# A change to a kernel

A Trainium2 kernel in raw Bass. Each change is traced through the code before it is run; then its result is given, and at the end why.

## The inputs

The reference program's inputs, by name, type and shape:

~~~text
x: float32 [64, 64, 512]
itok_B_0_7: int32 [64]
itok_B_0_6: int32 [64]
L0_cond_weights: float32 [8, 64, 64]
L0_ffn_w_gate_up: float32 [4096, 512]
L0_ffn_w_proj: float32 [512, 2048]
L1_cond_W: float32 [512, 512]
L1_cond_A: float32 [8, 16, 512]
L1_cond_Bm: float32 [8, 512, 16]
L1_cond_scalings: float32 [8]
L1_ffn_router_w: float32 [4096, 512]
L1_ffn_router_b: float32 [4096]
L1_ffn_expert_w: float32 [8, 512, 512]
L1_ffn_expert_b: float32 [8, 512]
~~~

## The kernel

This version passes the check below. Parts that the changes do not touch are left out, as marked.

~~~python
from contextlib import ExitStack
import concourse.bass as bass
from concourse import mybir
F32 = mybir.dt.float32
F32R = mybir.dt.float32r
BF16 = mybir.dt.bfloat16
I32 = mybir.dt.int32
U16 = mybir.dt.uint16
ALU = mybir.AluOpType
ACT = mybir.ActivationFunctionType
AX = mybir.AxisListType
P = 128
D = 512
DC = D // P
NB_SAMPLES = 64
C = 64
T = NB_SAMPLES * C
BLK = 512
SUB = BLK // P
NBLK = T // BLK
SPB = BLK // C
HID = 4 * D
HC = HID // P
GROUP = 64
E = 8
RANK = 16
NT = T // P
PT = 8
KT = 12
KD = 2
EPS = 1.1920928955078125e-07
SCALE_FLOOR = 1.0011717677116394e-08
UW = 2 * D
STEP = [128.0, 32.0, 8.0, 2.0]
UNITS = [u for j in range(HC) for u in ([("up", j), ("down", j // 2)] if j % 2 == 0 else [("up", j)])]
NU = len(UNITS)
def units_of(j):
    return [k for k, u in enumerate(UNITS) if u == ("up", j) or (j % 2 == 0 and u == ("down", j // 2))]
FRONT_AT = {1: ("t0",), 2: ("t1",), 3: ("xa",), 5: ("h0",), 7: ("h1",)}
RING = 6
AHEAD = 2
GU_ORDER = []
FIRST = ["q0", "q1", "mix0@0", "mix1@0", "q2"]
PAIRS = HC // 2
def quant_of(h):
    return [3 * h + 3, 3 * h + 4, 3 * h + 5] if h < PAIRS - 1 else []
# ... lines 47 to 62 left out
SECOND = ["ss"] + [f"gu{_j}" for _j in range(HC - AHEAD, HC)] + ["t0", "t1", "xa", "h0", "h1"]
GU_ORDER += [(1, _j) for _j in range(HC - AHEAD, HC)]
REST = ["mix0", "mix1", "ss"]
# ... lines 66 to 68 left out
TAIL = ["ss", "t0", "t1", "xa", "h0", "h1"]
KEPT = list(range(HC - RING, HC - 1))
SECOND_ORDER = KEPT + list(range(HC - RING)) + [HC - 1]
def second_slot(p):
    if p == HC - 1:
        return (HC - 1) % RING
    return KEPT[p % len(KEPT)] % RING
def second_ring(p):
    return 1 if p == HC - 1 else p % 4
def second_freed(p):
    if p < 2:
        return HC - 1 + p
    return HC + (HC - 2 if p == HC - 1 else p - 3)
def use(i, name):
    if isinstance(i, int):
        if i < 2 and f"{name}@{i}" in FIRST:
            n = FIRST.index(f"{name}@{i}")
        elif i == 0:
            n = FIRST.index(name)
        elif i == 1:
            n = len(FIRST) + SECOND.index(name)
        elif i == NBLK:
            n = len(FIRST) + len(SECOND) + (NBLK - 2) * len(REST) + TAIL.index(name)
        else:
            n = len(FIRST) + len(SECOND) + (i - 2) * len(REST) + REST.index(name)
        return n, n
    base = len(FIRST) + len(SECOND) - 2 * len(REST) + REST.index(name)
    return i * len(REST) + base, base
def gu_count(i, j):
    return GU_ORDER.index((i, j)) if isinstance(i, int) and i < 2 else i * HC + j
def first_block(i):
    return isinstance(i, int) and i == 0
assert len(REST) % 2 == 0 and len(FIRST) % 2 == 0 and len(SECOND) % 2 == 0
def build(nc, x, idx7, idx6, cond_w, w_ffn, WcT, AT, Bt, scal, rwT, rb, ewT, eb, out):
    h_dram = nc.dram_tensor("h_scratch", (NT, P, DC, 2, P), F32, kind="Internal").ap()
    lead_dram = nc.dram_tensor("lead_scratch", (NT, P, D), F32, kind="Internal").ap()
    code_dram = nc.dram_tensor("code_scratch", (NT, P, 4 * D), BF16, kind="Internal").ap()
    hid_dram = nc.dram_tensor("hid_scratch", (HC - RING, P, BLK), F32, kind="Internal").ap()
    x1_dram = nc.dram_tensor("x1_scratch", (T, D), F32, kind="Internal").ap()
    root = ExitStack()
    with root:
        def sb(name, shape, dt, ctx=root):
            return ctx.enter_context(nc.sbuf_tensor(name, shape, dt))
        def pb(name, shape, ctx=root, dt=F32):
            return ctx.enter_context(nc.psum_tensor(name, shape, dt))
        def sem(name):
            return root.enter_context(nc.semaphore(name))
        ident = sb("ident", [P, P], F32)
        pa = ExitStack()
        wgu = sb("wgu", [P, DC, 2 * HID], F32R, pa)
        wpj = sb("wpj", [P, HC, D], F32R, pa)
        y_hi = sb("y_hi", [P, DC, BLK], F32R, pa)
        y_lo = sb("y_lo", [P, DC, BLK], F32R, pa)
        x_mix = sb("x_mix", [P, SUB, D], F32, pa)
        gate = sb("gate", [P, 2, BLK], F32, pa)
        hid = sb("hid", [P, 2, BLK], F32, pa)
        hid_hi = sb("hid_hi", [P, 2, BLK], F32R, pa)
        hid_lo = sb("hid_lo", [P, 2, BLK], F32R, pa)
        mixw = sb("mixw", [P, SUB, P], F32, pa)
        mixw1 = sb("mixw1", [P, SUB, P], F32, pa)
        hid1 = sb("hid1", [P, RING, BLK], F32, pa)
        group_mean = sb("group_mean", [P, P], BF16, pa)
        py = ExitStack()
        y1_hi = sb("y1_hi", [P, DC, BLK], F32R, py)
        y1_lo = sb("y1_lo", [P, DC, BLK], F32R, py)
        py.close()
        wc_hi = sb("wc_hi", [P, DC, D], F32R, pa)
        wc_lo = sb("wc_lo", [P, DC, D], F32R, pa)
        a_hi = sb("a_hi", [P, DC, P], F32R, pa)
        a_lo = sb("a_lo", [P, DC, P], F32R, pa)
        b_hi = sb("b_hi", [P, D], F32R, pa)
        b_lo = sb("b_lo", [P, D], F32R, pa)
        x_res = sb("x_res", [P, SUB, D], F32, pa)
        sq = sb("sq", [P, BLK], F32, pa)
        sumsq = sb("sumsq", [P, BLK], F32, pa)
        ones_col = sb("ones_col", [P, 1], F32, pa)
        var = sb("var", [P, SUB], F32, pa)
        inv = sb("inv", [P, SUB], F32, pa)
        minus_half = sb("minus_half", [P, SUB], F32, pa)
        subject_i = sb("subject_i", [1, NB_SAMPLES], I32, pa)
        idx_i = sb("idx_i", [P, NB_SAMPLES], I32, pa)
        adapter_i = sb("adapter_i", [P, 1], I32, pa)
        adapter_f = sb("adapter_f", [P, 1], F32, pa)
        scal_sb = sb("scal_sb", [P, 1], F32, pa)
        lmask = sb("lmask", [P, NB_SAMPLES], F32, pa)
        pq = ExitStack()
        q_raw = sb("q_raw", [P, 3, UW], F32, pq)
        q_mag = sb("q_mag", [P, 3, UW], BF16, pq)
        q_sign = sb("q_sign", [P, 3, UW], BF16, pq)
        q_scale = sb("q_scale", [P, UW], BF16, pq)
        q_gap = sb("q_gap", [P, UW], BF16, pq)
        q_res = sb("q_res", [P, 2, UW], BF16, pq)
        pq.close()
        x1t_hi = sb("x1t_hi", [P, DC, BLK], F32R, pa)
        x1t_lo = sb("x1t_lo", [P, DC, BLK], F32R, pa)
        xa = sb("xa", [P, BLK], F32, pa)
        xa_hi = sb("xa_hi", [P, BLK], F32R, pa)
        xa_lo = sb("xa_lo", [P, BLK], F32R, pa)
        ht = sb("ht", [P, 2, 2, BLK], F32R, pa)
        slot = [pb(f"slot{s}", [P, 2, BLK], pa) for s in range(2)]
        pj = [pb(f"pj{s}", [P, D], pa) for s in range(SUB)]
        pa.close()
        pbc = ExitStack()
        raw_stack = ExitStack()
        rraw = sb("rraw", [P, E, DC, D], F32, raw_stack)
        raw_stack.close()
        rw_lo = sb("rw_lo", [P, E, DC, D], F32R, pbc)
        rw_hi = sb("rw_hi", [P, E, DC, D], F32R, pbc)
        hb = sb("hb", [P, 2, DC, 2, P], F32R, pbc)
        p2 = ExitStack()
        HO = D // 2
        p4 = ExitStack()
        eb_sb = sb("eb_sb", [P, E, D], F32, p4)
        p4.close()
        bias_sb = sb("bias_sb", [P, 2, E, HO], F32, p2)
        wts = sb("wts", [P, 2, 2, D], F32, p2)
# ... lines 185 to 190 left out
        L = sb("L", [P, 2, E, HO], F32, p2)
        p3 = ExitStack()
        acc = sb("acc", [P, 2, D], F32, p3)
        xin = sb("xin", [P, 2, D], F32, p3)
        res = sb("res", [P, 2, D], F32, p3)
        p3.close()
        top4 = sb("top4", [P, 4, HO], F32, p2)
        low4 = sb("low4", [P, 4, HO], F32, p2)
# ... lines 199 to 205 left out
        plane = [pb(f"plane{s}", [P, 2, HO], p2) for s in range(4)]
        p2.close()
        p3 = ExitStack()
        ex = [pb(f"ex{s}", [P, D], p3) for s in range(E)]
        p3.close()
        pbc.close()
        pe3 = ExitStack()
        eraw = sb("eraw", [P, E, DC, D], F32, pe3)
        pe3.close()
        ew_lo = sb("ew_lo", [P, E, DC, D], F32R, pe3)
        ew_hi = sb("ew_hi", [P, E, DC, D], F32R, pe3)
        pe3.close()
        raw_small = sem("raw_small")
        small_in = sem("small_in")
        consts = sem("consts")
        dconst = sem("dconst")
        lm = sem("lm")
        ident_ready = sem("ident_ready")
        w_hi_ready = sem("w_hi_ready")
        w_lo_ready = sem("w_lo_ready")
        subject_in = sem("subject_in")
        xmix_in = sem("xmix_in")
# ... lines 228 to 231 left out
        mixw1_in = sem("mixw1_in")
        hid1_out = [sem(f"hid1_out{s}") for s in range(RING)]
        hid1_in = [sem(f"hid1_in{s}") for s in range(RING)]
        qraw_in = [sem(f"qraw_in{b}") for b in range(3)]
        filled = sem("filled")
# ... lines 237 to 289 left out
        A_USES = len(FIRST) + len(SECOND) + (NBLK - 2) * len(REST) + len(TAIL)
        def l1_use(l, name):
            return use(l + 1, name)
        def act_halves(i, k):
            if isinstance(i, int) and i == 0:
                return k
            return 2 + (i - 1) * 6 + k
        def l1_halves(l, k):
            if isinstance(l, int) and l == NBLK - 1:
                return 2 + (NBLK - 1) * 6 + k
            return act_halves(l + 1, 2 + k)
        XB = x.rearrange("(i s p) t -> i p s t", s=SUB, p=P)
        X1B = x1_dram.rearrange("(i s p) t -> i p s t", s=SUB, p=P)
        HB = h_dram.rearrange("(i s) p c v k -> i c v p s k", s=SUB)
        HT = h_dram.rearrange("n p c v k -> n p (c v k)")
        OT = out.rearrange("(n p) d -> n p d", p=P)
        X1T = x1_dram.rearrange("(n p) d -> n p d", p=P)
        def split_slot(i, j):
            if isinstance(i, int) and i == 1:
                r = second_ring(j)
                hi, lo = (hid_hi, hid_lo) if r < 2 else (y_hi, y_lo)
                return hi[:, r % 2, :], lo[:, r % 2, :]
            return hid_hi[:, j % 2, :], hid_lo[:, j % 2, :]
        def one(ap, i):
            if isinstance(i, int):
                return ap[i]
            names = " ".join("abcdef"[:len(ap.shape) - 1])
            return ap[bass.ds(i, 1)].rearrange(f"z {names} -> (z a) {names[2:]}"
                                               .replace("(z a)", "(z a)"))
        @block.sync
        def _(sp):
            def gather_mix(i, w, done, samples=range(SPB)):
                for q in samples:
                    v = sp.value_load(subject_i[0:1, bass.ds(i * SPB + q, 1)], min_val=0, max_val=E - 1)
                    r = (q % 2) * C
                    sp.dma_start(w[r:r + C, q // 2, r:r + C],
                                 cond_w[bass.ds(v * C, C), :]).then_inc(done, 16)
            def load_h(n, u):
                sp.dma_start(hb[:, u, :, :, :].bitcast(F32).rearrange("p c v k -> p (c v k)"), one(HT, n)).then_inc(hb_in[u], 16)
            def keep_hid(j):
                sp.wait_ge(drained, use(1, f"gu{j}")[0] + 1)
                sp.dma_start(hid_dram[j], hid1[:, j % RING, :]).then_inc(hid1_out[j % RING], 16)
            def fetch_hid(r):
                p = len(KEPT) + r
                sp.wait_ge(hid1_out[r % RING], 16 * (r // RING + 1))
                sp.wait_ge(lo_ready, HC + r + 1)
                sp.wait_ge(sq_ready, HC + r + 1)
                sp.dma_start(hid1[:, second_slot(p), :], hid_dram[r]).then_inc(hid1_in[second_slot(p)], 16)
            sp.dma_start(subject_i[:, :], idx7).then_inc(subject_in, 16)
            sp.wait_ge(dconst, 2)
            sp.wait_ge(subject_in, 16)
            gather_mix(0, mixw, mixw_in, range(SPB // 2))
            def load_raw(k):
                sp.wait_ge(q_in, 2 * (k - 2))
                sp.dma_start(q_raw[:, k % 3, :], w_ffn[k]).then_inc(qraw_in[k % 3], 16)
            sp.dma_start(x_res[:, :, :], one(XB, 1)).then_inc(xmix1_in, 16)
            gather_mix(1, mixw1, mixw1_in, range(3))
            load_raw(3)
            load_raw(4)
            gather_mix(1, mixw1, mixw1_in, range(3, SPB))
            sp.dma_start(hid1[:, RING - 2, :].rearrange("p (c n) -> p c n", c=DC),
                         AT.rearrange("(c p) n -> p c n", p=P)).then_inc(raw_small, 16)
            sp.dma_start(hid1[:, RING - 1, :], Bt).then_inc(raw_small, 16)
            sp.dma_start(idx_i[:, :], idx6).then_inc(small_in, 16)
            sp.dma_start(scal_sb[:, :], scal).then_inc(small_in, 16)
            for k in range(5, NU):
                load_raw(k)
                if k == 9:
                    sp.wait_ge(drained, use(1, "mix1")[0] + 1)
                    sp.dma_start(x_mix[:, :, :], WcT.rearrange("(c p) n -> p c n", p=P)).then_inc(raw_small, 16)
                    sp.dma_start(x_res[:, :, :], one(XB, 0)).then_inc(xres_in, 16)
                for j in range(HC - RING):
                    if k == units_of(j + RING)[0]:
                        keep_hid(j)
            for r in range(5):
                fetch_hid(r)
            sp.wait_ge(w_lo_ready, 3)
            sp.dma_start(x_mix[:, :, :], one(XB, 2)).then_inc(xmix_in, 16)
            gather_mix(2, mixw, mixw_in)
            for r in range(5, HC - RING):
                fetch_hid(r)
            with sp.Fori(3, NBLK) as i:
                mixed = sp.snap(use(i - 1, "mix1")[0] + 1)
                sp.wait_ge(drained, mixed)
                sp.dma_start(x_mix[:, :, :], one(XB, i)).then_inc(xmix_in, 16)
                gather_mix(i, mixw, mixw_in)
            sp.wait_ge(drained, use(NBLK - 1, "mix1")[0] + 1)
            sp.dma_start(bias_sb[:, :, :, :], rb).then_inc(braw_in, 16)
            sp.wait_ge(drained, use(NBLK - 1, f"gu{HC - 1}")[0] + 1)
            for e in range(E):
                sp.dma_start(rraw[:, e, :, :].rearrange("p c o -> p (c o)"), rwT[e]).then_inc(rraw_in[e], 16)
                if e == 1:
                    sp.wait_ge(proj_done, NBLK * HC)
                    load_h(0, 0)
            load_h(1, 1)
            sp.wait_ge(h_stored, 128 * NBLK)
            def spill_lead(n, u):
                sp.dma_start(one(lead_dram, n), lead[:, u, :]).then_inc(lead_out[u], 16)
            def spill_half(n, s):
                sp.dma_start(one(code_dram, n)[:, s * (2 * D):(s + 1) * (2 * D)],
                             half_code[:, s, :, :].bitcast(BF16).rearrange("p q n -> p (q n)")).then_inc(half_out[s], 16)
            def load_lead(n, u):
                sp.dma_start(lead_in[:, u, :], one(lead_dram, n)).then_inc(spill_in[u], 16)
            def load_halves(n):
                sp.dma_start(half_in[:, :, :, :].bitcast(BF16).rearrange("p s q n -> p (s q n)"), one(code_dram, n)).then_inc(half_in_done, 16)
            def spill(n, u, first, both, second):
                sp.wait_ge(joined, first)
                spill_half(n, 0)
                sp.wait_ge(lead_ready, both)
                spill_lead(n, u)
                sp.wait_ge(joined, second)
                spill_half(n, 1)
# ... lines 402 to 411 left out
            def tiles(m):
                left = [sp.snap(m * (2 * PT) + (u + 1) * PT) for u in range(2)]
                marks = [[sp.snap(m * 4 + (2 * u + k)) for k in (1, 2, 2)] for u in range(2)]
                for u in range(2):
                    sp.wait_ge(plane_filled, left[u])
                    load_h(m * 2 + (2 + u), u)
                    spill(m * 2 + u, u, *marks[u])
# ... lines 419 to 441 left out
            def ahead(n, u, wait):
                sp.wait_ge(exp_step, wait)
                sp.dma_start(xin[:, u, :], one(X1T, n + 2)).then_inc(x1_in[u], 16)
            def ahead_choices(n, u, wait, ready):
                sp.wait_ge(decoded, ready)
                load_halves(n + 3)
                sp.wait_ge(summed, wait)
                load_lead(n + 3, 1 - u)
# ... lines 450 to 459 left out
                sp.wait_ge(lead_out[u], 16 * (NT // 2))
                sp.wait_ge(half_out[u], 16 * NT)
            for n in range(NT - 4, NT - 2):
                ahead(n, n % 2, n * E + 1)
                if n + 3 < NT:
                    ahead_choices(n, n % 2, (n + 2) * E, n + 3)
            for u in range(2):
                sp.wait_ge(out_done[u], 16 * (NT // 2))
        @block.gpsimd
        def _(pool):
            pool.wait_ge(dconst, 1)
            pool.wait_ge(subject_in, 16)
            for q in range(SPB // 2, SPB):
                v = pool.value_load(subject_i[0:1, q:q + 1], min_val=0, max_val=E - 1)
                r = (q % 2) * C
                pool.dma_start(mixw[r:r + C, q // 2, r:r + C], cond_w[bass.ds(v * C, C), :]).then_inc(mixw0_in, 16)
            nc.gpsimd.iota(adapter_i[:, :], pattern=[[0, 1]], base=0, channel_multiplier=1).then_inc(consts, 1)
            nc.gpsimd.memset(ident[:, :], 0.0).then_inc(ident_ready, 1)
            pool.wait_ge(ident_ready, 1)
            nc.gpsimd.affine_select(out=ident[:, :], in_=ident[:, :], compare_op=ALU.not_equal, fill=1.0,
                                    base=0, pattern=[[-1, P]], channel_multiplier=1).then_inc(ident_ready, 1)
            nc.gpsimd.memset(minus_half[:, :], -0.5).then_inc(ident_ready, 1)
            pool.wait_ge(ident_ready, 3)
            def power(i):
                pool.wait_ge(drained, use(i + 1, "ss")[0] + 1)
                if not (isinstance(i, int) and i == 0):
                    pool.wait_ge(x1_ready, i * SUB)
                nc.gpsimd.tensor_tensor(inv[:, :], var[:, :], minus_half[:, :], ALU.pow).then_inc(inv_ready, 1)
            power(0)
            with pool.Fori(1, NBLK - 1) as i:
                power(i)
            power(NBLK - 1)
        @block.scalar
        def _(act):
            def small_weights():
                act.wait_ge(raw_small, 32)
                nc.scalar.activation(a_hi[:, :, :], hid1[:, RING - 2, :].rearrange("p (c n) -> p c n", c=DC), ACT.Copy).then_inc(w_hi_ready, 1)
                nc.scalar.activation(b_hi[:, :], hid1[:, RING - 1, :], ACT.Copy).then_inc(w_hi_ready, 1)
            def linear_weights():
                act.wait_ge(raw_small, 48)
                act.wait_ge(filled, use(1, f"gu{HC - 1}")[0] + 1)
                nc.scalar.activation(wc_hi[:, :, :], x_mix[:, :, :], ACT.Copy).then_inc(w_hi_ready, 1)
            def mix(i):
                y = y1_hi if isinstance(i, int) and i == 1 else y_hi
                for u in range(2):
                    n, s = use(i, f"mix{u}")
                    act.wait_ge(filled, n + 1)
                    nc.scalar.activation(y[:, 2 * u:2 * u + 2, :], slot[s % 2][:, :, :], ACT.Copy)\
                        .then_inc(act_half, 1)
            def quant_in(k):
                act.wait_ge(qraw_in[k % 3], 16 * (k // 3 + 1))
                if k >= 3:
                    act.wait_ge(q_done, k - 2)
                nc.scalar.activation(q_mag[:, k % 3, :], q_raw[:, k % 3, :], ACT.Abs).then_inc(q_in, 1)
                nc.scalar.activation(q_sign[:, k % 3, :], q_raw[:, k % 3, :], ACT.Sign).then_inc(q_in, 1)
            def quant_mean(k):
                n, s = use(0, f"q{k}")
                act.wait_ge(filled, n + 1)
                act.wait_ge(q_step, 4 * (k - 1) + 1)
                nc.scalar.activation(q_scale[:, :], slot[s % 2][:, :, :].rearrange("p a n -> p (a n)"), ACT.Copy).then_inc(mean_ready, 1)
            def quant_out(k):
                act.wait_ge(q_done, k + 1)
                what, j = UNITS[k]
                if what == "up":
                    nc.scalar.activation(wgu[:, :, 2 * j * P:(2 * j + 2) * P],
                                         q_res[:, k % 2, :].rearrange("p (c k) -> p c k", c=DC), ACT.Copy).then_inc(w_done, 1)
                else:
                    nc.scalar.activation(wpj[:, 2 * j:2 * j + 2, :],
                                         q_res[:, k % 2, :].rearrange("p (c k) -> p c k", c=2), ACT.Copy).then_inc(w_done, 1)
            def silu(i, j):
                n, s = use(i, f"gu{j}")
                act.wait_ge(filled, n + 1)
                if isinstance(i, int) and i < 2:
                    k = gu_count(i, j)
                    if k >= 2:
                        act.wait_ge(drained, use(GU_ORDER[k - 2][0], f"gu{GU_ORDER[k - 2][1]}")[0] + 1)
                else:
                    k = j
                    act.wait_ge(drained, (use(i, f"gu{j - 2}")[0] if j >= 2 else use(i, "mix0")[0]) + 1)
                nc.scalar.activation(gate[:, k % 2, :], slot[s % 2][:, 0, :], ACT.Silu).then_inc(gate_ready, 1)
            def high(i, j, h):
                if isinstance(i, int) and i == 1:
                    if j in (2, 3):
                        act.wait_ge(filled, use(0, f"gu{HC - 1}")[0] + 1)
                    else:
                        act.wait_ge(proj_done, second_freed(j))
                elif not (first_block(i) and j < 2):
                    act.wait_ge(proj_done, i * HC + (j - 1))
                nc.scalar.activation(split_slot(i, j)[0], h, ACT.Copy).then_inc(hi_ready, 1)
            def square(i, j, h):
                if first_block(i) and j == 0:
                    act.wait_ge(table_in, 1)
                else:
                    act.wait_ge(ss_ready, i * HC + j)
                nc.scalar.activation(sq[:, :], h, ACT.Square).then_inc(sq_ready, 1)
            def high_and_square(i, j, h):
                high(i, j, h)
                square(i, j, h)
            hid_square = square
            def hidden(i, j, square=True):
                act.wait_ge(drained, use(i, f"gu{j}")[0] + 1)
                high(i, j, hid[:, j % 2, :])
                if square:
                    hid_square(i, j, hid[:, j % 2, :])
            def second_hidden(p):
                j = SECOND_ORDER[p]
                if j in KEPT or j == HC - 1:
                    act.wait_ge(drained, use(1, f"gu{j}")[0] + 1)
                else:
                    act.wait_ge(hid1_in[second_slot(p)], 16 * (j // len(KEPT) + 1))
                high_and_square(1, p, hid1[:, second_slot(p), :])
            def turn(l, u):
                n, s = l1_use(l, f"t{u}")
                act.wait_ge(filled, n + 1)
                nc.scalar.activation(x1t_hi[:, 2 * u:2 * u + 2, :], slot[s % 2][:, :, :], ACT.Copy).then_inc(act_half, 1)
                if u == 1 and not (isinstance(l, int) and l == NBLK - 1):
                    act.wait_ge(x1_stored, (l + 1) * 16)
                    act.dma_start(x_res[:, :, :], one(XB, l + 1)).then_inc(xres_in, 16)
            def adapt(l):
                act.wait_ge(xa_masked, l + 1)
                nc.scalar.activation(xa_hi[:, :], xa[:, :], ACT.Copy).then_inc(xa_hi_ready, 1)
            def copy_h(l, u):
                n, s = l1_use(l, f"h{u}")
                act.wait_ge(filled, n + 1)
                if u == 1:
                    act.wait_ge(h_stored, l * 128 + 64)
                nc.scalar.activation(ht[:, :, 0, :], slot[s % 2][:, :, :], ACT.Copy).then_inc(act_half, 1)
            def send_h(l, u):
                n, s = l1_use(l, f"h{u}")
# ... lines 589 to 595 left out
            def store_h(l, u):
                copy_h(l, u)
                send_h(l, u)
            def store_x1(i):
                act.wait_ge(x1_ready, (i + 1) * SUB)
                act.dma_start(one(X1B, i), x_res[:, :, :]).then_inc(x1_stored, 16)
# ... lines 602 to 605 left out
            act.wait_ge(dconst, 3)
            nc.scalar.activation(sq[:, 0:1], ones_col[:, :], ACT.Silu).then_inc(table_in, 1)
            quant_in(0)
            quant_in(1)
            quant_out(0)
            mix(0)
            quant_in(2)
            quant_in(3)
            for h in range(PAIRS):
                j = 2 * h
                more = h < PAIRS - 1
                if more:
                    quant_in(3 * h + 4)
                silu(0, j)
                quant_out(3 * h + 1)
                if h:
                    silu(1, j - 2)
                quant_out(3 * h + 2)
                act.wait_ge(drained, use(0, f"gu{j}")[0] + 1)
                square(0, j, hid[:, j % 2, :])
                if more:
                    quant_mean(3 * h + 4)
                    quant_in(3 * h + 5)
                silu(0, j + 1)
                high(0, j, hid[:, j % 2, :])
                if more:
                    quant_out(3 * h + 3)
                act.wait_ge(drained, use(0, f"gu{j + 1}")[0] + 1)
                square(0, j + 1, hid[:, (j + 1) % 2, :])
                high(0, j + 1, hid[:, (j + 1) % 2, :])
                if h:
                    silu(1, j - 1)
                else:
                    mix(1)
                if h < PAIRS - 2:
                    quant_in(3 * h + 6)
                if h == 0:
                    small_weights()
            second_hidden(0)
            silu(1, HC - 2)
            for p in range(1, 4):
                second_hidden(p)
            silu(1, HC - 1)
            store_x1(0)
            linear_weights()
            for p in range(4, HC):
                second_hidden(p)
                if p in (5, 6):
                    turn(0, p - 5)
                if p == 8:
                    adapt(0)
                if p == 10:
                    store_h(0, 0)
                if p == 13:
                    store_h(0, 1)
            act.wait_ge(h_stored, 128)
            with act.Fori(2, NBLK) as i:
                mix(i)
                for j in range(HC):
                    silu(i, j)
                    if j == 0:
                        store_x1(i - 1)
                    hidden(i, j)
                    if j in (1, 2):
                        turn(i - 1, j - 1)
                    if j == 3:
                        adapt(i - 1)
                    if j == 5:
                        store_h(i - 1, 0)
                    if j == 7:
                        store_h(i - 1, 1)
                act.wait_ge(h_stored, i * 128)
            def split_router(e):
                act.wait_ge(rraw_in[e], 16)
                nc.scalar.activation(rw_hi[:, e, :, :], rraw[:, e, :, :], ACT.Copy).then_inc(rhi, 1)
            def seed(s, b):
                nc.scalar.activation(plane[b][:, :, :], bias_sb[:, s, 2 * b:2 * b + 2, :], ACT.Copy).then_inc(seeded, 1)
            act.wait_ge(proj_done, NBLK * HC)
            split_router(0)
            split_router(1)
            store_x1(NBLK - 1)
# ... lines 687 to 703 left out
            def evacuate(n, s, planes=range(4)):
                for b in planes:
                    act.wait_ge(plane_filled, n * PT + (4 * s + b + 1))
                    nc.scalar.activation(L[:, s, 2 * b:2 * b + 2, :], plane[b][:, :, :], ACT.Copy).then_inc(evac, 1)
                    if not (isinstance(n, int) and n == NT - 1 and s == 1):
                        act.wait_ge(evac, n * PT + (4 * s + b + 1))
                        seed(1 - s, b)
# ... lines 711 to 721 left out
            def router(n, u):
                evacuate(n, 0)
                if not (isinstance(n, int) and n == 0):
                    stand(n - 1, 1)
                evacuate(n, 1)
                stand(n, 0)
            def weigh(n, u, trip):
                act.wait_ge(spill_in[u], trip * 16 + 16)
                if not (isinstance(n, int) and n < 2):
                    act.wait_ge(summed, n * E - E)
                nc.scalar.activation(wts[:, u, 0, :], lead_in[:, u, :], ACT.Sigmoid).then_inc(w_ready, 1)
                nc.scalar.activation(wts[:, u, 1, :], lead_in[:, u, :], ACT.Sigmoid, scale=-1.0).then_inc(w_ready, 1)
# ... lines 734 to 748 left out
            def split_expert(e):
                act.wait_ge(eraw_in[e], 16)
                nc.scalar.activation(ew_hi[:, e, :, :], eraw[:, e, :, :], ACT.Copy).then_inc(ehi, 1)
            evacuate(NT - 1, 0)
            stand(NT - 2, 1)
# ... lines 754 to 762 left out
            def store(n, u):
                if isinstance(n, int) and n == 0:
                    act.wait_ge(bias_step, E)
                act.wait_ge(exp_step, n * E + E)
                act.dma_start(one(OT, n), res[:, u, :]).then_inc(out_done[u], 16)
            def load_h(n, u):
                act.dma_start(hb[:, u, :, :, :].bitcast(F32).rearrange("p c v k -> p (c v k)"), one(HT, n)).then_inc(hb_in[u], 16)
            def seed_expert(n, e):
                act.wait_ge(exp_step, n * E + (e + 1))
                nc.scalar.activation(ex[e][:, :], eb_sb[:, e, :], ACT.Copy).then_inc(ex_seeded, 1)
            act.wait_ge(eb_in, 16)
            def pair(m):
                for u in range(2):
                    if not (isinstance(m, int) and u == 0):
                        weigh(m * 2 + (u + 2), u, m + 1)
                    for e in range(E):
                        seed_expert(m * 2 + u, e)
                    if isinstance(m, int) and u == 0:
                        weigh(2, 0, 1)
                    store(m * 2 + u, u)
                    load_h(m * 2 + (u + 2), u)
            pair(0)
            with act.Fori(1, NT // 2 - 1) as m:
                pair(m)
            for e in range(E):
                seed_expert(NT - 2, e)
            store(NT - 2, 0)
            store(NT - 1, 1)
        @block.vector
        def _(dve):
            nc.vector.memset(mixw[:, :, :], 0.0).then_inc(dconst, 1)
            nc.vector.memset(mixw1[:, :, :], 0.0).then_inc(dconst, 1)
            nc.vector.memset(ones_col[:, :], 1.0).then_inc(dconst, 1)
            nc.vector.memset(group_mean[:, :], 0.0).then_inc(dconst, 1)
            dve.wait_ge(dconst, 4)
            for g in range(P // GROUP):
                o = slice(g * GROUP, (g + 1) * GROUP)
                nc.vector.memset(group_mean[o, o], 1.0 / GROUP).then_inc(dconst, 1)
            def small_weights():
                dve.wait_ge(w_hi_ready, 2)
                nc.vector.tensor_tensor(a_lo[:, :, :], hid1[:, RING - 2, :].rearrange("p (c n) -> p c n", c=DC),
                                        a_hi[:, :, :].bitcast(F32), ALU.subtract).then_inc(w_lo_ready, 1)
                nc.vector.tensor_tensor(b_lo[:, :], hid1[:, RING - 1, :], b_hi[:, :].bitcast(F32), ALU.subtract).then_inc(w_lo_ready, 1)
                dve.wait_ge(small_in, 32)
                dve.wait_ge(consts, 1)
                nc.vector.tensor_scalar(adapter_i[:, :], adapter_i[:, :], 4, None, ALU.logical_shift_right).then_inc(lm, 1)
                nc.vector.tensor_copy(lmask[:, :], idx_i[:, :]).then_inc(lm, 1)
                dve.wait_ge(lm, 2)
                nc.vector.tensor_copy(adapter_f[:, :], adapter_i[:, :]).then_inc(lm, 1)
                dve.wait_ge(lm, 3)
                nc.vector.tensor_scalar(lmask[:, :], lmask[:, :], adapter_f[:, 0:1], scal_sb[:, 0:1],
                                        ALU.is_equal, ALU.mult).then_inc(lm, 1)
            def linear_weights():
                dve.wait_ge(w_hi_ready, 3)
                nc.vector.tensor_tensor(wc_lo[:, :, :], x_mix[:, :, :], wc_hi[:, :, :].bitcast(F32), ALU.subtract).then_inc(w_lo_ready, 1)
            def mix(i):
                hi, lo = (y1_hi, y1_lo) if isinstance(i, int) and i == 1 else (y_hi, y_lo)
                for u in range(2):
                    n, s = use(i, f"mix{u}")
                    dve.wait_ge(act_half, act_halves(i, u) + 1)
                    nc.vector.tensor_tensor(lo[:, 2 * u:2 * u + 2, :], slot[s % 2][:, :, :],
                                            hi[:, 2 * u:2 * u + 2, :].bitcast(F32), ALU.subtract).then_inc(drained, 1)
            def quant_scale(k):
                n, s = use(0, f"q{k}")
                dve.wait_ge(filled, n + 1)
                nc.vector.tensor_scalar(q_scale[:, :], slot[s % 2][:, :, :].rearrange("p a n -> p (a n)"),
                                        SCALE_FLOOR, None, ALU.max).then_inc(drained, 1)
            def quant_floor(k):
                dve.wait_ge(mean_ready, (k - 1) // 3)
                nc.vector.tensor_scalar(q_scale[:, :], q_scale[:, :], SCALE_FLOOR, None, ALU.max).then_inc(drained, 1)
            def quant_gap(k):
                n, s = use(0, f"q{k}")
                mag, res_k = q_mag[:, k % 3, :], q_res[:, k % 2, :]
                dve.wait_ge(drained, n + 1)
                nc.vector.tensor_tensor(q_gap[:, :], q_scale[:, :], mag, ALU.subtract).then_inc(q_step, 1)
                if k >= 2:
                    dve.wait_ge(w_done, k - 1)
                dve.wait_ge(q_step, 4 * k + 1)
                nc.vector.tensor_tensor(res_k, q_gap[:, :], mag, ALU.add).then_inc(q_step, 1)
            def quant_sign(k):
                mag, sign, res_k = q_mag[:, k % 3, :], q_sign[:, k % 3, :], q_res[:, k % 2, :]
                dve.wait_ge(q_step, 4 * k + 2)
                nc.vector.tensor_tensor(q_gap[:, :], q_gap[:, :], mag, ALU.is_lt).then_inc(q_step, 1)
                dve.wait_ge(q_step, 4 * k + 3)
                nc.vector.tensor_tensor(res_k, res_k, q_gap[:, :], ALU.mult).then_inc(q_step, 1)
                dve.wait_ge(q_step, 4 * k + 4)
                dve.wait_ge(q_in, 2 * k + 2)
                nc.vector.tensor_tensor(res_k, res_k, sign, ALU.mult).then_inc(q_done, 1)
            def quant(k):
                quant_scale(k)
                quant_gap(k)
                quant_sign(k)
            def product(i, j):
                n, s = use(i, f"gu{j}")
                dve.wait_ge(gate_ready, gu_count(i, j) + 1)
                if not (first_block(i) and j < 2):
                    dve.wait_ge(sq_ready, i * HC + (j - 1))
                    dve.wait_ge(lo_ready, i * HC + (j - 1))
                g = gu_count(i, j) % 2 if isinstance(i, int) else j % 2
                nc.vector.tensor_tensor(hid[:, j % 2, :], gate[:, g, :], slot[s % 2][:, 1, :], ALU.mult).then_inc(drained, 1)
            def second_product(j):
                n, s = use(1, f"gu{j}")
                dve.wait_ge(gate_ready, gu_count(1, j) + 1)
                if j in (RING - 2, RING - 1):
                    dve.wait_ge(w_lo_ready, 2)
                if j >= RING:
                    dve.wait_ge(hid1_out[j % RING], 16 * (j // RING))
                nc.vector.tensor_tensor(hid1[:, j % RING, :], gate[:, gu_count(1, j) % 2, :], slot[s % 2][:, 1, :],
                                        ALU.mult).then_inc(drained, 1)
            def low(i, j, h):
                dve.wait_ge(hi_ready, i * HC + (j + 1))
                if isinstance(i, int) and i == 1:
                    if j in (2, 3):
                        dve.wait_ge(filled, use(0, f"gu{HC - 1}")[0] + 1)
                    else:
                        dve.wait_ge(proj_done, second_freed(j))
                elif not (first_block(i) and j < 2):
                    dve.wait_ge(proj_done, i * HC + (j - 1))
                hi, lo = split_slot(i, j)
                nc.vector.tensor_tensor(lo, h, hi.bitcast(F32), ALU.subtract).then_inc(lo_ready, 1)
            def squares(i, j):
                dve.wait_ge(sq_ready, i * HC + (j + 1))
                if j == 0:
                    if not first_block(i):
                        dve.wait_ge(filled, use(i, "ss")[0] + 1)
                    nc.vector.tensor_copy(sumsq[:, :], sq[:, :]).then_inc(ss_ready, 1)
                else:
                    dve.wait_ge(ss_ready, i * HC + j)
                    nc.vector.tensor_tensor(sumsq[:, :], sumsq[:, :], sq[:, :], ALU.add).then_inc(ss_ready, 1)
            def low_and_squares(i, j, h):
                low(i, j, h)
                squares(i, j)
            def hidden(i, j):
                product(i, j)
                low_and_squares(i, j, hid[:, j % 2, :])
            def second_hidden(p):
                low_and_squares(1, p, hid1[:, second_slot(p), :])
            def finish(i):
                n, s = use(i + 1, "ss")
                dve.wait_ge(filled, n + 1)
                dve.wait_ge(proj_done, (i + 1) * HC)
                if not (isinstance(i, int) and i == 0):
                    dve.wait_ge(inv_ready, i)
                nc.vector.tensor_scalar(var[:, :], slot[s % 2][:, 0, 0:SUB], 1.0 / HID, EPS, ALU.mult, ALU.add).then_inc(drained, 1)
                dve.wait_ge(inv_ready, i + 1)
                dve.wait_ge(xres_in, 16 * (i + 1))
                for k in range(SUB):
                    nc.vector.scalar_tensor_tensor(x_res[:, k, :], pj[k][:, :], inv[:, k:k + 1], x_res[:, k, :],
                                                   ALU.mult, ALU.add).then_inc(x1_ready, 1)
            def turn(l, u):
                n, s = l1_use(l, f"t{u}")
                dve.wait_ge(act_half, l1_halves(l, u) + 1)
                nc.vector.tensor_tensor(x1t_lo[:, 2 * u:2 * u + 2, :], slot[s % 2][:, :, :],
                                        x1t_hi[:, 2 * u:2 * u + 2, :].bitcast(F32), ALU.subtract).then_inc(drained, 1)
            def adapt(l):
                n, s = l1_use(l, "xa")
# ... lines 919 to 926 left out
                dve.wait_ge(xa_hi_ready, l + 1)
                nc.vector.tensor_tensor(xa_lo[:, :], xa[:, :], xa_hi[:, :].bitcast(F32), ALU.subtract).then_inc(drained, 1)
            def split_h(l, u):
                n, s = l1_use(l, f"h{u}")
                dve.wait_ge(act_half, l1_halves(l, 2 + u) + 1)
                nc.vector.tensor_tensor(ht[:, :, 1, :], slot[s % 2][:, :, :], ht[:, :, 0, :].bitcast(F32),
                                        ALU.subtract).then_inc(drained, 1)
            quant(0)
            quant(1)
            mix(0)
            for h in range(PAIRS):
                j = 2 * h
                more = h < PAIRS - 1
                a, b = 3 * h + 3, 3 * h + 4
                quant(3 * h + 2)
                product(0, j)
                if h:
                    squares(0, j - 1)
                    second_product(j - 2)
                if more:
                    quant_scale(a)
                    quant_gap(a)
                squares(0, j)
                if more:
                    quant_floor(b)
                    quant_sign(a)
                product(0, j + 1)
                low(0, j, hid[:, j % 2, :])
                if more:
                    quant_gap(b)
                low(0, j + 1, hid[:, (j + 1) % 2, :])
                if h:
                    second_product(j - 1)
                else:
                    mix(1)
                if more:
                    quant_sign(b)
                if h == 0:
                    small_weights()
            squares(0, HC - 1)
            finish(0)
            second_hidden(0)
            second_product(HC - 2)
            for p in range(1, 4):
                second_hidden(p)
            second_product(HC - 1)
            linear_weights()
            for p in range(4, HC):
                second_hidden(p)
                if p in (5, 6):
                    turn(0, p - 5)
                if p == 8:
                    adapt(0)
                if p == 10:
                    split_h(0, 0)
                if p == 13:
                    split_h(0, 1)
            with dve.Fori(2, NBLK) as i:
                mix(i)
                finish(i - 1)
                for j in range(HC):
                    hidden(i, j)
                    if j in (1, 2):
                        turn(i - 1, j - 1)
                    if j == 3:
                        adapt(i - 1)
                    if j == 5:
                        split_h(i - 1, 0)
                    if j == 7:
                        split_h(i - 1, 1)
            def split_router(e):
                dve.wait_ge(rhi, e + 1)
                nc.vector.tensor_tensor(rw_lo[:, e, :, :], rraw[:, e, :, :], rw_hi[:, e, :, :].bitcast(F32),
                                        ALU.subtract).then_inc(rlo, 1)
            finish(NBLK - 1)
            split_router(0)
            split_router(1)
            turn(NBLK - 1, 0)
            turn(NBLK - 1, 1)
            split_router(2)
            adapt(NBLK - 1)
            split_router(3)
            split_router(4)
# ... lines 1010 to 1016 left out
            FIELD = 0x7F800000
            FOLD = 0x7B80
            def join(n, s):
                dve.wait_ge(placed, n * 8 + 4 * (s + 1))
                if not (isinstance(n, int) and n == 0):
                    dve.wait_ge(half_out[s], n * 16)
                bits = sgn[:, s, :].bitcast(U16).rearrange("p (e n) -> p e n", e=E)
                tt(half_code[:, s, :, :], bits[:, 0:4, :], bits[:, 4:8, :], ALU.bitwise_or).then_inc(joined, 1)
            def decode(n, k):
# ... lines 1026 to 1034 left out
                dve.wait_ge(dec, n * 4 + 3)
                tt(digits[:, 1, :], digits[:, 1, :], digits[:, 0, :], ALU.subtract).then_inc(dec, 1)
                dve.wait_ge(dec, n * 4 + 4)
                if not (isinstance(n, int) and n < 2):
# ... lines 1039 to 1042 left out
            def half(n, s, u, trip, joins=True):
                cnt = [0]
                def step(ins):
                    ins.then_inc(tour, 1)
                    cnt[0] += 1
                def after(k):
                    dve.wait_ge(tour, n * (2 * KT) + (s * KT + k))
# ... lines 1050 to 1068 left out
                after(10)
                step(tt(L[:, s, 0:4, :], L[:, s, 0:4, :], m2[:, :].unsqueeze(1).to_broadcast([P, 4, HO]), ALU.subtract))
                step(tt(L[:, s, 4:8, :], L[:, s, 4:8, :], m2[:, :].unsqueeze(1).to_broadcast([P, 4, HO]), ALU.subtract))
                assert cnt[0] == KT
                if s == 0 and not (isinstance(n, int) and n < 2):
                    dve.wait_ge(lead_out[u], trip * 16)
                tt(lead[:, u, s * HO:(s + 1) * HO], m1[:, :], m2[:, :], ALU.subtract).then_inc(lead_ready, 1)
            def router(n, u, trip):
                half(n, 0, u, trip)
                half(n, 1, u, trip)
# ... lines 1079 to 1106 left out
            def split_expert(e):
                dve.wait_ge(ehi, e + 1)
                nc.vector.tensor_tensor(ew_lo[:, e, :, :], eraw[:, e, :, :], ew_hi[:, e, :, :].bitcast(F32),
                                        ALU.subtract).then_inc(elo, 1)
            for e in range(3):
                split_expert(e)
# ... lines 1113 to 1115 left out
            def bias(e):
                if e:
                    dve.wait_ge(bias_step, e)
                nc.vector.scalar_tensor_tensor((res if e == E - 1 else acc)[:, 0, :], eb_sb[:, e, :], c_ring[:, 0, e:e + 1],
                                               acc[:, 0, :], ALU.mult, ALU.add).then_inc(bias_step, 1)
# ... lines 1121 to 1134 left out
            def tile(n, k, pair):
                for e in range(E):
                    expert(n, e, k, pair)
                    if not isinstance(n, int) or n + 2 < NT:
                        if e == 0:
                            decode(n + 2, (k + 2) % 4)
                        total(n + 2, e, (k + 2) % 4)
# ... lines 1142 to 1160 left out
        def _(pe):
            mm = nc.tensor.matmul
            def take(n):
                if not (isinstance(n, int) and n < 2):
                    pe.wait_ge(drained, n - 1)
            def mix(i):
                second = isinstance(i, int) and i == 1
                if second:
                    pe.wait_ge(xmix1_in, 16)
                    pe.wait_ge(mixw1_in, 16 * SPB)
                else:
                    pe.wait_ge(xmix_in, 16 if first_block(i) else i * 16)
                    pe.wait_ge(mixw_in, 8 * SPB if first_block(i) else i * (16 * SPB) - 8 * SPB)
                    if first_block(i):
                        pe.wait_ge(mixw0_in, 8 * SPB)
                data, w = (x_res, mixw1) if second else (x_mix, mixw)
                for u in range(2):
                    n, s = use(i, f"mix{u}")
                    take(n)
                    for b in range(2):
                        c = 2 * u + b
                        for k in range(SUB):
                            last = mm(slot[s % 2][:, b, k * P:(k + 1) * P], data[:, k, c * P:(c + 1) * P], w[:, k, :],
                                      start=True, stop=True)
                    last.then_inc(filled, 1)
            def quant(k):
                n, s = use(0, f"q{k}")
                take(n)
                pe.wait_ge(q_in, 2 * k + 1)
                for b in range(2):
                    last = mm(slot[s % 2][:, b, :], group_mean[:, :], q_mag[:, k % 3, b * D:(b + 1) * D], start=True, stop=True)
                last.then_inc(filled, 1)
# ... lines 1193 to 1219 left out
            def squares(i):
                n, s = use(i + 1, "ss")
                take(n)
                pe.wait_ge(ss_ready, (i + 1) * HC)
                for k in range(SUB):
                    last = mm(slot[s % 2][:, 0, k:k + 1], sumsq[:, k * P:(k + 1) * P], ones_col[:, :], start=True, stop=True)
                last.then_inc(filled, 1)
# ... lines 1227 to 1236 left out
            def adapt(l):
                n, s = l1_use(l, "xa")
                take(n)
                pe.wait_ge(drained, l1_use(l, "t1")[0] + 1)
                prods = [(w, y, c) for c in range(DC) for w, y in ((a_hi, x1t_hi), (a_hi, x1t_lo), (a_lo, x1t_hi))]
                for q, (w, y, c) in enumerate(prods):
                    last = mm(slot[s % 2][:, 0, :], w[:, c, :], y[:, c, :], start=(q == 0), stop=(q == len(prods) - 1))
                last.then_inc(filled, 1)
            def linear(l, u):
                n, s = l1_use(l, f"h{u}")
                take(n)
                for b in range(2):
# ... lines 1249 to 1254 left out
                    if u == 0 and b == 0:
                        pe.wait_ge(drained, l1_use(l, "xa")[0] + 1)
                    mm(slot[s % 2][:, b, :], b_hi[:, o], xa_hi[:, :], start=False, stop=False)
                    mm(slot[s % 2][:, b, :], b_hi[:, o], xa_lo[:, :], start=False, stop=False)
                    last = mm(slot[s % 2][:, b, :], b_lo[:, o], xa_hi[:, :], start=False, stop=True)
                last.then_inc(filled, 1)
            pe.wait_ge(dconst, 4 + P // GROUP)
# ... lines 1262 to 1334 left out
            def router(n, u, trip):
                for s in range(2):
                    for b in range(4):
                        group(n, u, trip, s, b)
# ... lines 1339 to 1383 left out
def kernel(**inputs):
# ... lines 1385 to 1390 left out
    laid_out = {
        "x": g["x"].reshape(T, D),
        "idx7": g["itok_B_0_7"].reshape(1, NB_SAMPLES),
        "idx6": np.broadcast_to(g["itok_B_0_6"].reshape(1, NB_SAMPLES), (P, NB_SAMPLES)),
        "cond_w": g["L0_cond_weights"].reshape(E * C, C),
        "w_ffn": np.stack([(up[j] if what == "up" else down[j]) for what, j in UNITS]),
        "WcT": g["L1_cond_W"].T,
        "AT": g["L1_cond_A"].reshape(E * RANK, D).T,
        "Bt": g["L1_cond_Bm"].transpose(0, 2, 1).reshape(E * RANK, D),
        "scal": np.repeat(g["L1_cond_scalings"], RANK).reshape(P, 1),
        "rwT": g["L1_ffn_router_w"].reshape(D, E, DC, P).transpose(1, 3, 2, 0).reshape(E, P, DC * D),
        "rb": np.broadcast_to(g["L1_ffn_router_b"].reshape(1, 2, D // 2, E).transpose(0, 1, 3, 2), (P, 2, E, D // 2)),
# ... lines 1403 to 1407 left out
    for name, a in laid_out.items():
        a = np.ascontiguousarray(a)
        arrays[f"in_{name}"] = a
        args.append(nc.dram_tensor(f"in_{name}", a.shape, mybir.dt.from_np(a.dtype), kind="ExternalInput").ap())
    args.append(nc.dram_tensor("out_0", (T, D), F32, kind="ExternalOutput").ap())
# ... lines 1413 to 1416 left out
~~~

## The check

Each version is built for the chip and then run in the instruction-level simulator with its race detector on. The run must end, and the outputs must be finite and agree with the reference within bounds. A version can fail by a data race, a semaphore race, a deadlock, NaN or inf, wrong values, a read of memory that it has not written, or a refusal by the build. The simulator fills memory that was never written with NaN and refuses most reads of bytes that still belong to an earlier tile.

## Change 1, to the kernel above

~~~diff
--- before.py
+++ after.py
@@ -135,9 +135,13 @@
         wc_hi = sb("wc_hi", [P, DC, D], F32R, pa)
         wc_lo = sb("wc_lo", [P, DC, D], F32R, pa)
         a_hi = sb("a_hi", [P, DC, P], F32R, pa)
+        small_raw = ExitStack()
+        a_raw = sb("a_raw", [P, DC, P], F32, small_raw)
+        b_raw = sb("b_raw", [P, D], F32, small_raw)
+        small_raw.close()
         a_lo = sb("a_lo", [P, DC, P], F32R, pa)
+        b_lo = sb("b_lo", [P, D], F32R, pa)
         b_hi = sb("b_hi", [P, D], F32R, pa)
-        b_lo = sb("b_lo", [P, D], F32R, pa)
         x_res = sb("x_res", [P, SUB, D], F32, pa)
         sq = sb("sq", [P, BLK], F32, pa)
         sumsq = sb("sumsq", [P, BLK], F32, pa)
@@ -347,13 +351,13 @@
             load_raw(3)
             load_raw(4)
             gather_mix(1, mixw1, mixw1_in, range(3, SPB))
-            sp.dma_start(hid1[:, RING - 2, :].rearrange("p (c n) -> p c n", c=DC),
-                         AT.rearrange("(c p) n -> p c n", p=P)).then_inc(raw_small, 16)
-            sp.dma_start(hid1[:, RING - 1, :], Bt).then_inc(raw_small, 16)
-            sp.dma_start(idx_i[:, :], idx6).then_inc(small_in, 16)
-            sp.dma_start(scal_sb[:, :], scal).then_inc(small_in, 16)
             for k in range(5, NU):
                 load_raw(k)
+                if k == 8:
+                    sp.dma_start(a_raw[:, :, :], AT.rearrange("(c p) n -> p c n", p=P)).then_inc(raw_small, 16)
+                    sp.dma_start(b_raw[:, :], Bt).then_inc(raw_small, 16)
+                    sp.dma_start(idx_i[:, :], idx6).then_inc(small_in, 16)
+                    sp.dma_start(scal_sb[:, :], scal).then_inc(small_in, 16)
                 if k == 9:
                     sp.wait_ge(drained, use(1, "mix1")[0] + 1)
                     sp.dma_start(x_mix[:, :, :], WcT.rearrange("(c p) n -> p c n", p=P)).then_inc(raw_small, 16)
@@ -493,8 +497,8 @@
         def _(act):
             def small_weights():
                 act.wait_ge(raw_small, 32)
-                nc.scalar.activation(a_hi[:, :, :], hid1[:, RING - 2, :].rearrange("p (c n) -> p c n", c=DC), ACT.Copy).then_inc(w_hi_ready, 1)
-                nc.scalar.activation(b_hi[:, :], hid1[:, RING - 1, :], ACT.Copy).then_inc(w_hi_ready, 1)
+                nc.scalar.activation(a_hi[:, :, :], a_raw[:, :, :], ACT.Copy).then_inc(w_hi_ready, 1)
+                nc.scalar.activation(b_hi[:, :], b_raw[:, :], ACT.Copy).then_inc(w_hi_ready, 1)
             def linear_weights():
                 act.wait_ge(raw_small, 48)
                 act.wait_ge(filled, use(1, f"gu{HC - 1}")[0] + 1)
@@ -639,14 +643,13 @@
                     mix(1)
                 if h < PAIRS - 2:
                     quant_in(3 * h + 6)
-                if h == 0:
-                    small_weights()
             second_hidden(0)
             silu(1, HC - 2)
             for p in range(1, 4):
                 second_hidden(p)
             silu(1, HC - 1)
             store_x1(0)
+            small_weights()
             linear_weights()
             for p in range(4, HC):
                 second_hidden(p)
@@ -800,9 +803,9 @@
                 nc.vector.memset(group_mean[o, o], 1.0 / GROUP).then_inc(dconst, 1)
             def small_weights():
                 dve.wait_ge(w_hi_ready, 2)
-                nc.vector.tensor_tensor(a_lo[:, :, :], hid1[:, RING - 2, :].rearrange("p (c n) -> p c n", c=DC),
+                nc.vector.tensor_tensor(a_lo[:, :, :], a_raw[:, :, :],
                                         a_hi[:, :, :].bitcast(F32), ALU.subtract).then_inc(w_lo_ready, 1)
-                nc.vector.tensor_tensor(b_lo[:, :], hid1[:, RING - 1, :], b_hi[:, :].bitcast(F32), ALU.subtract).then_inc(w_lo_ready, 1)
+                nc.vector.tensor_tensor(b_lo[:, :], b_raw[:, :], b_hi[:, :].bitcast(F32), ALU.subtract).then_inc(w_lo_ready, 1)
                 dve.wait_ge(small_in, 32)
                 dve.wait_ge(consts, 1)
                 nc.vector.tensor_scalar(adapter_i[:, :], adapter_i[:, :], 4, None, ALU.logical_shift_right).then_inc(lm, 1)
@@ -863,8 +866,6 @@
             def second_product(j):
                 n, s = use(1, f"gu{j}")
                 dve.wait_ge(gate_ready, gu_count(1, j) + 1)
-                if j in (RING - 2, RING - 1):
-                    dve.wait_ge(w_lo_ready, 2)
                 if j >= RING:
                     dve.wait_ge(hid1_out[j % RING], 16 * (j // RING))
                 nc.vector.tensor_tensor(hid1[:, j % RING, :], gate[:, gu_count(1, j) % 2, :], slot[s % 2][:, 1, :],
@@ -961,8 +962,6 @@
                     mix(1)
                 if more:
                     quant_sign(b)
-                if h == 0:
-                    small_weights()
             squares(0, HC - 1)
             finish(0)
             second_hidden(0)
@@ -970,6 +969,7 @@
             for p in range(1, 4):
                 second_hidden(p)
             second_product(HC - 1)
+            small_weights()
             linear_weights()
             for p in range(4, HC):
                 second_hidden(p)
~~~

### Trace

**Step 1. The hunks in order.**
- Allocation: adds `a_raw` [P, DC, P] and `b_raw` [P, D] in a stack closed before `a_lo`. `b_lo` now precedes `b_hi`.
- Sync queue: the loads of AT, Bt, idx6 and scal move from before the `range(5, NU)` loop to `k == 8`. AT and Bt land in `a_raw` and `b_raw`, not `hid1` slots 4 and 5. Semaphores: `raw_small`, `small_in`.
- Scalar `small_weights`: reads the new names.
- Scalar main: `small_weights` moves from h == 0 to after `store_x1(0)`, before `linear_weights`.
- Vector `small_weights`: reads the new names.
- `second_product`: loses `wait_ge(w_lo_ready, 2)` for j = 4, 5.
- Vector main: `small_weights` moves from h == 0 to after `second_product(HC - 1)`.

**Step 2. Addresses.** `a_raw` is 4·128·4 = 2048 B per partition and `b_raw` is 512·4 = 2048 B. After the close, `a_lo` (2048 B) takes the bytes of `a_raw` and `b_lo` (2048 B) those of `b_raw`, if the stack allocator reuses freed space in order, as `py` with `wc_hi`/`wc_lo` relies on. `b_hi` follows. The sum a_hi + a_lo + b_lo + b_hi is still 8192 B, so `x_res` and everything after it keep their addresses. Peak space does not grow.

Does another early tile share these bytes? `y1_hi` and `y1_lo` are 8192 B each and cover exactly `wc_hi` and `wc_lo`, ending where `a_hi` begins. The `pq` tiles start after `lmask`. Nothing else touches `a_raw` or `b_raw` in the first phase.

**Step 3. The in-place subtraction.** `tensor_tensor(a_lo, a_raw, a_hi.bitcast(F32), subtract)` writes over its own first input. Output and input are [P, 4, 128] at the same start with the same order, so each element is read before it is replaced. The Trainium skill gives `tensor_tensor` no 2-port mode, so no half of the row is written ahead of its read. Can the scalar engine still be reading `a_raw`? `dve.wait_ge(w_hi_ready, 2)` follows both copies, `a_hi` and `b_hi`, and closes it. All operands are in SBUF and start on partition 0, and F32R is reached through `bitcast`, as before.

**Step 4. First write of the new names.** `a_raw` is written by `sp.dma_start(a_raw...)` from AT viewed as [128, 4, 128], and `b_raw` from Bt [128, 512]. Both shapes agree. They are issued after `load_raw(8)`, which waits `q_in >= 12`, that is after `quant_in(5)`. No earlier owner of the bytes exists, so no wait is missing on the destination side. The reads sit behind `raw_small >= 32`.

**Step 5. The count on `raw_small`.** Three loads add to it: AT 16, Bt 16, then WcT 16 at k == 9. Could 32 be met by other than AT and Bt? The scalar engine now reaches `wait_ge(raw_small, 32)` after block 1's gate work, long after WcT was issued. The DMA rules say that two DMAs in flight on one semaphore can fill each other's count, and same-queue issue gives no completion order. By that rule alone, 32 could include WcT's increments while AT or Bt lacks some.

Was this exposure there before? WcT waited on `q_in >= 14` (through `load_raw(9)`) and on `drained` past `mix1` of block 1. The old scalar order was `mix(1)`, `quant_in(6)`, `small_weights`. Both conditions for WcT can hold before the old wait runs, so nothing ordered the old wait before WcT's issue either. At the new wait the total will likely already be 48.

Between issue at k == 8 and WcT lie `quant_in(6)` and mix1 of block 1. The scalar work from `quant_in(5)` to there is several whole-row activations, well above a 2 µs DMA. In an ordinary schedule AT and Bt land before WcT starts. This is a doubt of the race kind, not a certain fault.

**Step 6. `small_in`, `consts`, `lm`.** `small_in` gets 16 + 16 and is waited at 32, the full count. `consts` is raised once by iota. The chain lm = 2, 3, 4 stays inside `small_weights`. The vector `adapt(0)` that uses `lmask` comes at p == 8, after the moved call; its waits are partly left out.

**Step 7. Removed wait in `second_product`.** It protected staging in `hid1` slots 4 and 5. Those slots now have no staging reader or writer, and j = 4 and 5 are their first writes. For j = 10, 11 the line `hid1_out[j % RING]` ≥ 16 still guards reuse. The last, j = 15, uses slot 3 and waits for 32, matching `keep_hid(3)` and `keep_hid(9)`. Nothing is lost.

**Step 8. Deadlock.** Vector at `small_weights` waits `w_hi_ready >= 2`. The scalar side arrives after `silu(1, 15)` and `store_x1(0)`, which needs `x1_ready >= 4` from `finish(0)`, earlier in the vector order. Scalar needs `raw_small >= 32`, already sent by sync inside its load loop with no dependence on vector's `small_weights`. Sync's `w_lo_ready >= 3` comes after `fetch_hid(4)`, which needs `lo_ready` and `sq_ready` at 21, that is p = 4. Vector does p = 4 after `linear_weights`, and p = 4 uses a KEPT slot, so no fetch is needed. `w_lo_ready` still counts a_lo 1, b_lo 2, wc_lo 3. No cycle among printed lines.

**Step 9. Tensor-engine readers.** `adapt(0)` reads `a_hi`, `a_lo` after `drained` past t1. `turn(0, 1)` on vector is at p == 6, later than `small_weights`. Any direct wait on `w_lo_ready` by the tensor engine is in left-out lines. A wait for 2 placed before gu15 of block 1 would now hang, but no printed line shows one; a wait for 3 already had to come after `linear_weights`.

**Step 10. Second-phase overlap.** The swap of `b_lo` and `b_hi` stays within the same 4096 B. In `linear` the closing matmuls read both, and the last reads `b_lo`; `filled` marks the end of all of them. Any later reuse ordered after `linear` covers either order.

**Step 11. Weighing.** No certain fault appears. The riskiest new access is the in-place `a_lo` over `a_raw`, closed by `dve.wait_ge(w_hi_ready, 2)` and exact overlap. The remaining doubt is `raw_small >= 32` taken after WcT's increments, a possible semaphore race, with an unseen tensor-engine wait next. A pass is forecast.

Verdict before the run: it passes the check (chance of passing: 70 in 100).

### Result

The version passed the check.

## Why change 1 passed

A near version deadlocked:

~~~text
DeadlockException: Deadlock detected!
simulate(): machine quiescent with 9 timeline(s) still parked — deadlock:
  Core 0: DVE waits for an instruction of its own.
  The program has branches, so an instruction said to be still to come may never run.
  Core 0: DVE is stuck at I-3112 (TensorTensor, kernel.py:873): w_lo_ready (Sem107) is 0 and must be >= 2. DVE I-3444 (TensorTensor, kernel.py:806) would add 1, but comes 200 instructions after this wait, on the same engine; 2 more instructions would add to it.
[cut]
~~~

From that version to this one:

~~~diff
--- before.py
+++ after.py
@@ -867,6 +867,4 @@
                 n, s = use(1, f"gu{j}")
                 dve.wait_ge(gate_ready, gu_count(1, j) + 1)
-                if j in (RING - 2, RING - 1):
-                    dve.wait_ge(w_lo_ready, 2)
                 if j >= RING:
                     dve.wait_ge(hid1_out[j % RING], 16 * (j // RING))
~~~

The break is on the vector queue, which runs in program order. `small_weights()` now comes after `second_product(HC - 1)`. A wait for its `w_lo_ready` counts inside `second_product` would therefore wait for instructions further along the same queue.

The near version kept `if j in (RING - 2, RING - 1):` with `dve.wait_ge(w_lo_ready, 2)`. It stopped at I-3112 with `w_lo_ready` at 0. The next increment, I-3444, "comes 200 instructions after this wait, on the same engine". That wait is the j = 4 call, the first to take the branch, made at h = 3 through `second_product(j - 2)`. The message and the code order decide the case. In the kernel before the change, `small_weights()` at h == 0 came first and met the wait.

Deleting the wait is safe because `hid1` slots 4 and 5 no longer stage AT and Bt. The loads now go to `a_raw` and `b_raw`, and the small-weight reads follow them. So j = 4 and 5 are the first writes of those slots, and later reuse still has `dve.wait_ge(hid1_out[j % RING], 16 * (j // RING))`.

In the new place, `dve.wait_ge(w_hi_ready, 2)` holds the overwriting of the raw bytes until both scalar copies are done.

The trace in hindsight. Step 7 decided it: the removed wait guarded staging that has left `hid1`. Step 8 follows the new order and finds no cycle, but neither step says that keeping the wait would have hung the vector queue. Rechecked: `lo_ready` 21 for `fetch_hid(4)`, 32 for j = 15, `q_in` 12 and 14, and three `w_lo_ready` increments all hold.

Step 2 rests on how the allocator reuses freed space; steps 6, 9 and 10 rest partly on left-out lines. The pass settles, for the simulated run, step 5's doubt about `raw_small` and step 9's about an unseen tensor-engine wait. Step 9's holds for the program itself, since such a wait would have hung the run.

To carry over. When a producing block moves later on an in-order queue, look for earlier waits on its semaphore on that same queue. Remove such a wait only after checking that the accesses it kept apart no longer share the buffer, or are ordered another way.
